# A change to a kernel

A Trainium2 kernel in Tile for eight cores. Each change is traced through the code before it is run; then its result is given, and at the end why.

## The inputs

From the reference program:

~~~python
kernel_name = 'mk_seq_postln_d1_jaxref_r4_feef26'
_drawn_inputs = setup_float32
def setup_float32(seed: int=0):
    np.random.seed(seed)
    _w = jnp.asarray
    def _L0_attn_setup():
        import jax, jax.numpy as jnp
        import numpy as np
        B, N, C = (8, 1024, 256)
        key = jax.random.key(0)
        k1, k2, k3 = jax.random.split(key, 3)
        x = jax.random.normal(k1, (B, N, C), dtype=jnp.float32)
        w_qkv = jax.random.normal(k2, (3 * C, C), dtype=jnp.float32) * C ** (-0.5)
        w_conv1 = jax.random.normal(k3, (C,), dtype=jnp.float32) * C ** (-0.5)
        return {'x': x, 'w_qkv': w_qkv, 'w_conv1': w_conv1}
    _L0_attn_in = _L0_attn_setup()
    def _L0_ffn_setup():
        import jax, jax.numpy as jnp
        import numpy as np
        D = 256
        H = 192
        E = 8
        K = 2
        NS = 2
        ROUTE_SCALE = 1.0
        def _gated_mlp(x, w1, w2):
            h = x @ w1.T
            y, g = jnp.split(h, 2, axis=-1)
            return y * jax.nn.silu(g) @ w2.T
        key = jax.random.key(0)
        ks = jax.random.split(key, 6)
        s = 0.02
        return {'x': jax.random.normal(ks[0], (2, 256, D), jnp.float32), 'gate_w': jax.random.normal(ks[1], (E, D), jnp.float32) * s, 'W1': jax.random.normal(ks[2], (E, 2 * H, D), jnp.float32) * s, 'W2': jax.random.normal(ks[3], (E, D, H), jnp.float32) * s, 'Ws1': jax.random.normal(ks[4], (2 * NS * H, D), jnp.float32) * s, 'Ws2': jax.random.normal(ks[5], (D, NS * H), jnp.float32) * s}
    _L0_ffn_in = _L0_ffn_setup()
    _d = {'L0_attn_x': _L0_attn_in['x'], 'L0_attn_w_qkv': _L0_attn_in['w_qkv'], 'L0_attn_w_conv1': _L0_attn_in['w_conv1'], 'L0_ffn_gate_w': _L0_ffn_in['gate_w'], 'L0_ffn_W1': _L0_ffn_in['W1'], 'L0_ffn_W2': _L0_ffn_in['W2'], 'L0_ffn_Ws1': _L0_ffn_in['Ws1'], 'L0_ffn_Ws2': _L0_ffn_in['Ws2']}
    _x0 = _d['L0_attn_x']
    _d['L0_attn_x'] = jax.random.normal(jax.random.fold_in(jax.random.key(0), 1), (2, 2048, 256), dtype=_x0.dtype)
    del _x0
    return _d
def setup_float32(seed=0):
    import zlib
    import numpy as np
    out = dict(_drawn_inputs(seed))
    spreads = {}
    factors = {'L0_ffn_gate_w': 8.0,
     'L0_ffn_W1': 8.0,
     'L0_ffn_W2': 8.0,
     'L0_ffn_Ws1': 2.875,
     'L0_ffn_Ws2': 2.794}
    for name, (base, spread) in spreads.items():
        noise = np.random.default_rng([zlib.crc32(name.encode()), seed]).standard_normal(out[name].shape)
        drawn = base * np.exp(spread * noise) if base else spread * noise
        out[name] = jnp.asarray(drawn.astype(out[name].dtype))
    for name, factor in factors.items():
        out[name] = (out[name] * factor).astype(out[name].dtype)
    return out
def setup_inputs():
    return {k: jnp.asarray(v).astype(jnp.bfloat16) for k, v in setup_float32(0).items()}
~~~

## The kernel

This version passes the check below.

~~~python
import ml_dtypes
import numpy as np
import concourse.tile as tile
from concourse import mybir
import concourse.bass as bass
import concourse.bass_isa as bass_isa
F32 = mybir.dt.float32
BF = mybir.dt.bfloat16
AF = mybir.ActivationFunctionType
ALU = mybir.AluOpType
AX = mybir.AxisListType
def input_shard_spec():
    return {
        "L0_attn_x": ("core_a", ("core_b", "hbm"), None),
        "L0_ffn_W1": (("core_a", "core_b"), None, "hbm"),
        "L0_ffn_W2": (("core_a", "core_b"), "hbm", None),
    }
def kernel(tc, ins, outs):
    nc = tc.nc
    x = ins["L0_attn_x"][:, :, :]
    wqkv = ins["L0_attn_w_qkv"][:, :]
    wc1 = ins["L0_attn_w_conv1"][:]
    gw = ins["L0_ffn_gate_w"]
    W1 = ins["L0_ffn_W1"]
    W2 = ins["L0_ffn_W2"]
    Ws1 = ins["L0_ffn_Ws1"][:, :]
    Ws2 = ins["L0_ffn_Ws2"][:, :]
    out = outs[0][:, :, :]
    NB = -1.0e30
    EPS = 1e-5
    tblnp = np.zeros((8, 16, 16), np.float32)
    selbnp = np.zeros((8, 16, 128), ml_dtypes.bfloat16)
    for c in range(8):
        for r in range(16):
            selbnp[c, r, :] = 1.0 if (r // 8) == (c // 4) else 0.0
            tblnp[c, r, 8 + r // 2] = 1.0
            for q in range(8):
                tblnp[c, r, q] = 0.0 if (q // 4) == (c // 4) else NB
    tbl_d = nc.inline_tensor(tblnp, name="own_sel_table")
    selb_d = nc.inline_tensor(selbnp, name="own_selb_table")
    selnp = np.zeros((8, 4, 128), ml_dtypes.bfloat16)
    for p in range(4):
        selnp[2 * p, p, :64] = 1.0
        selnp[2 * p + 1, p, 64:] = 1.0
    selp_d = nc.inline_tensor(selnp, name="own_selp_table")
    id_d = nc.inline_tensor(np.eye(128).astype(ml_dtypes.bfloat16), name="own_ident")
    from contextlib import ExitStack
    es = ExitStack()
    with es:
        cst = es.enter_context(tc.tile_pool(name="cst", bufs=1))
        wk = es.enter_context(tc.tile_pool(name="wk", bufs=4))
        pbig = es.enter_context(tc.tile_pool(name="pbig", bufs=4, space=bass.MemoryType.PSUM))
        pz = es.enter_context(tc.tile_pool(name="pz", bufs=1, space=bass.MemoryType.PSUM))
        psm = es.enter_context(tc.tile_pool(name="psm", bufs=2, space=bass.MemoryType.PSUM))
        x_sb = cst.tile([128, 4, 256], BF, name="x_sb")
        nc.sync.dma_start(out=x_sb[:], in_=x.flatten().rearrange("(p i d) -> p i d", p=128, i=4))
        wq = cst.tile([128, 6, 256], BF, name="wq")
        wqv = wqkv.rearrange("(k p) d -> p k d", p=128)
        nc.scalar.dma_start(out=wq[:, 0:2, :], in_=wqv[:, 0:2, :])
        cw = cst.tile([128, 2], BF, name="cw")
        nc.scalar.dma_start(out=cw[:], in_=wc1.rearrange("(k p) -> p k", p=128))
        ident = cst.tile([128, 128], BF, name="ident")
        nc.sync.dma_start(out=ident[:], in_=id_d[:, :])
        nc.sync.dma_start(out=wq[:, 2:6, :], in_=wqv[:, 2:6, :])
        pid = nc.gpsimd.partition_id()
        tbl = cst.tile([16, 16], F32, name="tbl")
        nc.gpsimd.dma_start(out=tbl[:], in_=tbl_d[:, :, :][bass.ds(pid, 1), :, :].rearrange("o r f -> (o r) f"))
        selb = cst.tile([16, 128], BF, name="selb")
        nc.gpsimd.dma_start(out=selb[:], in_=selb_d[:, :, :][bass.ds(pid, 1), :, :].rearrange("o r f -> (o r) f"))
        w1n = cst.tile([128, 2, 384], BF, name="w1n")
        for e in range(2):
            nc.sync.dma_start(out=w1n[64 * e:64 * e + 64, :, :], in_=W1[e, :, :].rearrange("(s p j) d -> p s (j d)", s=2, p=64))
        w2n = cst.tile([128, 2, 192], BF, name="w2n")
        nc.sync.dma_start(out=w2n[:], in_=W2[:, :, :].rearrange("e p h -> p e h"))
        ws1n = cst.tile([128, 2, 768], BF, name="ws1n")
        nc.sync.dma_start(out=ws1n[:], in_=Ws1.rearrange("(s p j) d -> p s (j d)", s=2, p=128))
        gwn = cst.tile([8, 256], BF, name="gwn")
        nc.sync.dma_start(out=gwn[:], in_=gw[:, :])
        selp = cst.tile([8, 4, 128], BF, name="selp")
        nc.sync.dma_start(out=selp[:], in_=selp_d[:, :, :])
        ws2n = cst.tile([128, 2, 384], BF, name="ws2n")
        nc.sync.dma_start(out=ws2n[:], in_=Ws2.rearrange("(k p) h -> p k h", p=128))
        nc.scalar.preload_act_table_set("natural_log_exp_and_others")
        recv1 = cst.tile([16, 2, 256], BF, name="recv1")
        w1all = cst.tile([128, 8, 768], BF, name="w1all")
        w2all = cst.tile([128, 8, 384], BF, name="w2all")
        recvm = cst.tile([16, 8, 1], F32, name="recvm")
        recva = cst.tile([16, 2, 257], BF, name="recva")
        every = cst.tile([128, 8, 4, 256], BF, name="every")
        cc = es.enter_context(tc.collective(
            replica_groups=[list(range(8))],
            shared_outs=[recv1[:], recvm[:], recva[:], every[:], w1all[:], w2all[:]], sems=10))
        ET = mybir.EngineType
        es.enter_context(tc.manual_schedule(engines={ET.PE, ET.Activation, ET.DVE, ET.Pool}))
        ones = cst.tile([128, 128], BF, name="ones")
        nc.vector.memset(ones[:], 1.0)
        nhalf = cst.tile([128, 1], F32, name="nhalf")
        nc.vector.memset(nhalf[:], -0.5)
        dum = cst.tile([128, 1], F32, name="dum")
        nc.gpsimd.partition_all_reduce(dum[:], nhalf[:], 128, bass_isa.ReduceOp.max)
        def evac(dst, src, eng):
            if eng == "v":
                nc.vector.tensor_copy(dst, src)
            else:
                nc.scalar.copy(dst, src)
        def transposes(dst, blocks, eng):
            n = len(blocks)
            pt = pbig.tile([128, n, 128], BF, name="big")
            for i, b in enumerate(blocks):
                nc.tensor.transpose(pt[:, i, :b.shape[0]], b, ident[:b.shape[0], :b.shape[0]])
            evac(dst, pt[:], eng)
        xT = cst.tile([128, 2, 512], BF, name="xT")
        xc = cst.tile([128, 4, 256], BF, name="xc")
        xcT = cst.tile([128, 2, 512], BF, name="xcT")
        wkT = cst.tile([128, 2, 2, 128], BF, name="wkT")
        wvT = cst.tile([128, 2, 2, 128], BF, name="wvT")
        gwT = cst.tile([128, 2, 8], BF, name="gwT")
        ws1T = cst.tile([128, 2, 768], BF, name="ws1T")
        ws2T = cst.tile([128, 2, 384], BF, name="ws2T")
        w1m = cst.tile([128, 768], BF, name="w1m")
        w2m = cst.tile([128, 384], BF, name="w2m")
        def w1b(p, k, j, s):
            c = (3 * s + j) * 128
            return ws1T[:, k, c:c + 128] if p == 4 else w1all[:, 2 * p + k, c:c + 128]
        def w2b(p, j):
            c = 128 * j
            return ws2T[:, :, c:c + 128] if p == 4 else w2all[:, 2 * p:2 * p + 2, c:c + 128]
        yq = cst.tile([128, 15, 512], BF, name="yq")
        order = [4, 0, 1, 2, 3]
        def u_xT(k, eng):
            transposes(xT[:, k, :].rearrange("p (b c) -> p b c", c=128), [x_sb[:, i, 128 * k:128 * k + 128] for i in range(4)], eng)
        def u_xcT(k, eng):
            transposes(xcT[:, k, :].rearrange("p (b c) -> p b c", c=128), [xc[:, i, 128 * k:128 * k + 128] for i in range(4)], eng)
        def u_wq(dst, off, eng):
            transposes(dst[:].rearrange("p a b c -> p (a b) c"),
                       [wq[:, off + kc, 128 * kd:128 * kd + 128] for kd in range(2) for kc in range(2)], eng)
        def u_ws1(kd, eng):
            transposes(ws1T[:, kd, :].rearrange("p (b q) -> p b q", q=128),
                       [ws1n[:, s, 256 * j + 128 * kd:256 * j + 128 * kd + 128] for s in range(2) for j in range(3)], eng)
        def u_ws2(eng):
            transposes(ws2T[:].rearrange("p k (j d) -> p (k j) d", j=3),
                       [ws2n[:, kd, :].rearrange("p (q j) -> p q j", j=3)[:, :, j] for kd in range(2) for j in range(3)], eng)
        def u_w1(s, eng):
            transposes(w1m[:, 384 * s:384 * s + 384].rearrange("p (b q) -> p b q", q=128),
                       [w1n[:, s, 128 * j:128 * j + 128] for j in range(3)], eng)
        def u_w2(eng):
            transposes(w2m[:].rearrange("p (j d) -> p j d", j=3),
                       [w2n[:].rearrange("p e (q j) -> p e q j", j=3)[:, :, :, j] for j in range(3)], eng)
        def u_y(n, eng):
            p, j = order[n // 3], n % 3
            yp = pbig.tile([128, 512], F32, name="big")
            for k in range(2):
                nc.tensor.matmul(yp[:], lhsT=w1b(p, k, j, 0), rhs=xcT[:, k, :], start=(k == 0), stop=(k == 1))
            evac(yq[:, n, :], yp[:], eng)
        sumg = cst.tile([128, 8], F32, name="sumg")
        nmean = cst.tile([128, 4], F32, name="nmean")
        mv1 = cst.tile([128, 4, 2], F32, name="mv1")
        xg = cst.tile([128, 4, 8], F32, name="xg")
        wvm = cst.tile([128, 2, 2], BF, name="wvm")
        def u_gw():
            gps = pbig.tile([128, 2, 8], BF, name="big")
            for k in range(2):
                nc.tensor.transpose(gps[:, k, :], gwn[:, 128 * k:128 * k + 128], ident[:8, :8])
            nc.vector.tensor_copy(gwT[:], gps[:])
        def u_xg():
            xg_ps = pbig.tile([128, 5, 8], F32, name="big")
            for i in range(4):
                for k in range(2):
                    nc.tensor.matmul(xg_ps[:, i, :], lhsT=xT[:, k, 128 * i:128 * i + 128], rhs=gwT[:, k, :], start=(k == 0), stop=(k == 1))
            for k in range(2):
                nc.tensor.matmul(xg_ps[:, 4, :], lhsT=ones[:], rhs=gwT[:, k, :], start=(k == 0), stop=(k == 1))
            nc.vector.tensor_copy(sumg[:], xg_ps[:, 4, :])
            for i in range(4):
                nc.vector.scalar_tensor_tensor(out=xg[:, i, :], in0=sumg[:], scalar=nmean[:, i:i + 1], in1=xg_ps[:, i, :],
                                               op0=ALU.mult, op1=ALU.add)
        ws = cst.tile([128, 2], F32, name="wvs")
        def u_wv():
            pt = pbig.tile([128, 2, 2, 128], BF, name="big")
            for kd in range(2):
                for kc in range(2):
                    nc.tensor.transpose(pt[:, kd, kc, :], wq[:, 4 + kc, 128 * kd:128 * kd + 128], ident[:])
            for kd in range(2):
                nc.scalar.activation(wvT[:, kd, :, :], pt[:, kd, :, :], AF.Copy, accum_out=ws[:, kd:kd + 1])
        def u_wvm():
            nc.vector.tensor_scalar(wvm[:, :, 0:1], ws[:].unsqueeze(2), 1.0 / 256.0, None, op0=ALU.mult)
            nc.vector.scalar_tensor_tensor(out=wvm[:, :, 1:2], in0=ws[:].unsqueeze(2), scalar=1.0 / 256.0, in1=wvm[:, :, 0:1],
                                           op0=ALU.mult, op1=ALU.subtract)
        units = []
        def add(f, *a):
            units.append((f, a))
        add(u_ws1, 0, "a"); add(u_ws1, 1, "a"); add(u_gw); add(u_ws2, "a")
        add(u_xcT, 0, "a"); add(u_xcT, 1, "a"); add(u_wvm)
        for n in range(15):
            add(u_y, n, "v" if n == 9 else "a")
            if n == 5:
                add(u_xg)
        def fill(n):
            for _ in range(n):
                if units:
                    f, a = units.pop(0)
                    f(*a)
        ub = psm.tile([128, 256], F32, name="sm")
        for k in range(2):
            nc.tensor.matmul(ub[:], lhsT=cw[:, k:k + 1].to_broadcast([128, 128]), rhs=wq[:, k, :], start=(k == 0), stop=(k == 1))
        agent = cst.tile([128, 4], F32, name="agent")
        scr = cst.tile([128, 4, 256], F32, name="scr")
        for i in range(4):
            nc.vector.tensor_tensor_reduce(out=scr[:, i, :], in0=x_sb[:, i, :], in1=ub[:], scale=1.0 / 16.0, scalar=0.0,
                                           op0=ALU.mult, op1=ALU.add, accum_out=agent[:, i:i + 1])
        u_xT(0, "a")
        u_xT(1, "a")
        u_wq(wkT, 2, "a")
        u_w1(0, "a")
        u_w1(1, "a")
        u_w2("a")
        agb = cst.tile([128, 4, 2], BF, name="agb")
        nc.vector.tensor_copy(agb[:, :, 0:1], agent[:].unsqueeze(2))
        nc.vector.tensor_tensor(out=agb[:, :, 1:2], in0=agent[:].unsqueeze(2), in1=agb[:, :, 0:1], op=ALU.subtract)
        scol_ps = psm.tile([128, 2], F32, name="sm")
        for k in range(2):
            for h in range(2):
                for i in range(4):
                    nc.tensor.matmul(scol_ps[:, k:k + 1], lhsT=x_sb[:, i, 128 * k:128 * k + 128], rhs=agb[:, i, h:h + 1],
                                     start=(i == 0 and h == 0), stop=(i == 3 and h == 1))
        st1 = cst.tile([128, 4, 6], F32, name="st1")
        nc.vector.bn_stats(st1[:, 0, :], x_sb[:, 0, :])
        scol = cst.tile([128, 2, 2], BF, name="scol")
        nc.vector.tensor_copy(scol[:, :, 0:1], scol_ps[:].unsqueeze(2))
        nc.vector.tensor_tensor(out=scol[:, :, 1:2], in0=scol_ps[:].unsqueeze(2), in1=scol[:, :, 0:1], op=ALU.subtract)
        nc.vector.bn_stats(st1[:, 1, :], x_sb[:, 1, :])
        klp = psm.tile([2, 256], F32, name="sm")
        for k in range(2):
            nc.tensor.matmul(klp[:], lhsT=scol[:, k, :], rhs=wkT[:, k, :, :].rearrange("p a b -> p (a b)"), start=(k == 0), stop=(k == 1))
        kl_sb = cst.tile([2, 2, 256], BF, name="kl_sb")
        nc.vector.tensor_copy(kl_sb[:, 0, :], klp[:])
        nc.vector.tensor_tensor(out=kl_sb[:, 1, :], in0=klp[:], in1=kl_sb[:, 0, :], op=ALU.subtract)
        inc1 = cc.remote_dma_broadcast_einops(recv1[:], kl_sb[:], remote_sem=cc.sems[0], repeat="R p h f -> S (R p) h f")
        cc.wait_inc(cc.sems[0], inc1, acquire=[recv1[:]])
        for g in range(2):
            sl = slice(384 * g, 384 * g + 384)
            incw = cc.remote_dma_broadcast_einops(w1all[:, :, sl], w1m[:, sl], remote_sem=cc.sems[(7, 9)[g]], repeat="R p f -> S p R f")
            cc.wait_inc(cc.sems[(7, 9)[g]], incw, acquire=[w1all[:, :, sl]])
        incw2 = cc.remote_dma_broadcast_einops(w2all[:], w2m[:], remote_sem=cc.sems[8], repeat="R p f -> S p R f")
        cc.wait_inc(cc.sems[8], incw2, acquire=[w2all[:]])
        for i in range(2, 4):
            nc.vector.bn_stats(st1[:, i, :], x_sb[:, i, :])
        for i in range(4):
            nc.vector.bn_aggr(mv1[:, i, :], st1[:, i, :])
        nc.vector.tensor_scalar(nmean[:].unsqueeze(2), mv1[:, :, 0:1], -1.0, None, op0=ALU.mult)
        vxe = cst.tile([128, 4], F32, name="vxe")
        nc.vector.tensor_scalar(vxe[:].unsqueeze(2), mv1[:, :, 1:2], EPS, None, op0=ALU.add)
        for i in range(4):
            nc.vector.tensor_scalar(xc[:, i, :], x_sb[:, i, :], mv1[:, i, 0:1], None, op0=ALU.subtract)
        u_wv()
        fill(4)
        kl = psm.tile([128, 256], F32, name="sm")
        for h in range(2):
            nc.tensor.matmul(kl[:], lhsT=selb[:], rhs=recv1[:, h, :], start=(h == 0), stop=(h == 1))
        klc = pz.tile([128, 2], F32, name="z0")
        for k in range(2):
            for h in range(2):
                nc.tensor.matmul(klc[:, k:k + 1], lhsT=recv1[:, h, 128 * k:128 * k + 128], rhs=selb[:, 0:1], start=(h == 0), stop=(h == 1))
        nkm = cst.tile([128, 1], F32, name="nkm")
        nc.vector.tensor_reduce(out=nkm[:], in_=kl[:], axis=AX.X, op=ALU.max, negate=True)
        ecol = cst.tile([128, 2], F32, name="ecol")
        nc.scalar.activation(ecol[:], klc[:], AF.Exp, bias=nkm[:], scale=1.0)
        eb = cst.tile([128, 256], F32, name="eb")
        esum = cst.tile([128, 1], F32, name="esum")
        nc.scalar.activation(eb[:], kl[:], AF.Exp, bias=nkm[:], scale=1.0, accum_out=esum[:])
        ecb = cst.tile([128, 2, 2], BF, name="ecb")
        nc.vector.tensor_copy(ecb[:, :, 0:1], ecol[:].unsqueeze(2))
        nc.vector.tensor_tensor(out=ecb[:, :, 1:2], in0=ecol[:].unsqueeze(2), in1=ecb[:, :, 0:1], op=ALU.subtract)
        fill(3)
        kh = [(k, h) for k in range(2) for h in range(2)]
        b_ps = psm.tile([128, 2], F32, name="sm")
        for kd in range(2):
            for n, (k, h) in enumerate(kh):
                nc.tensor.matmul(b_ps[:, kd:kd + 1], lhsT=wq[:, 4 + k, 128 * kd:128 * kd + 128], rhs=ecb[:, k, h:h + 1], start=(n == 0), stop=(n == 3))
        bb = cst.tile([128, 2, 2], BF, name="bb")
        nc.vector.tensor_copy(bb[:, :, 0:1], b_ps[:].unsqueeze(2))
        nc.vector.tensor_tensor(out=bb[:, :, 1:2], in0=b_ps[:].unsqueeze(2), in1=bb[:, :, 0:1], op=ALU.subtract)
        rin = cst.tile([128, 1], F32, name="rin")
        nc.vector.reciprocal(rin[:], esum[:])
        fill(2)
        l_ps = psm.tile([128, 4], F32, name="sm")
        for i in range(4):
            for n, (k, h) in enumerate(kh):
                nc.tensor.matmul(l_ps[:, i:i + 1], lhsT=xT[:, k, 128 * i:128 * i + 128], rhs=bb[:, k, h:h + 1], start=(n == 0), stop=(n == 3))
        lm = cst.tile([128, 1], F32, name="lm")
        nc.vector.tensor_reduce(out=lm[:], in_=l_ps[:], axis=AX.X, op=ALU.max)
        gm = cst.tile([128, 1], F32, name="gm")
        nc.gpsimd.partition_all_reduce(gm[:], lm[:], 128, bass_isa.ReduceOp.max)
        nlm = cst.tile([128, 1], F32, name="nlm")
        nc.vector.tensor_scalar(nlm[:], gm[:], rin[:], -1.0, op0=ALU.mult, op1=ALU.mult)
        pf = cst.tile([128, 4], F32, name="pf")
        nc.scalar.activation(pf[:], l_ps[:], AF.Exp, bias=nlm[:], scale=rin[:])
        pc = cst.tile([128, 4, 2], BF, name="pc")
        nc.vector.tensor_copy(pc[:, :, 0:1], pf[:].unsqueeze(2))
        nc.vector.tensor_tensor(out=pc[:, :, 1:2], in0=pf[:].unsqueeze(2), in1=pc[:, :, 0:1], op=ALU.subtract)
        incm = cc.remote_dma_broadcast_einops(recvm[:], nlm[0:16, :], remote_sem=cc.sems[1], repeat="R p f -> S p R f")
        cc.wait_inc(cc.sems[1], incm, acquire=[recvm[:]])
        fill(4)
        yps = psm.tile([2, 257], F32, name="sm")
        for i in range(4):
            nc.tensor.matmul(yps[:, 0:256], lhsT=pc[:, i, :], rhs=x_sb[:, i, :], start=(i == 0), stop=(i == 3))
        for i in range(4):
            nc.tensor.matmul(yps[:, 256:257], lhsT=pc[:, i, :], rhs=ones[:, 0:1], start=(i == 0), stop=(i == 3))
        avs = cst.tile([2, 2, 257], BF, name="avs")
        nc.vector.tensor_copy(avs[:, 0, :], yps[:])
        nc.vector.tensor_tensor(out=avs[:, 1, :], in0=yps[:], in1=avs[:, 0, :], op=ALU.subtract)
        inca = cc.remote_dma_broadcast_einops(recva[:], avs[:], remote_sem=cc.sems[2], repeat="R p h f -> S (R p) h f")
        cc.wait_inc(cc.sems[2], inca, acquire=[recva[:]])
        fill(3)
        mm = cst.tile([16, 8], F32, name="mm")
        nc.vector.scalar_tensor_tensor(out=mm[:], in0=recvm[:].rearrange("p r o -> p (r o)"), scalar=-1.0, in1=tbl[:, 0:8], op0=ALU.mult, op1=ALU.add)
        nM = cst.tile([16, 1], F32, name="nM")
        nc.vector.tensor_reduce(out=nM[:], in_=mm[:], axis=AX.X, op=ALU.max, negate=True)
        wall = cst.tile([16, 8], F32, name="wall")
        nc.scalar.activation(wall[:], mm[:], AF.Exp, bias=nM[:], scale=1.0)
        wown = cst.tile([16, 1], F32, name="wown")
        scr8 = cst.tile([16, 8], F32, name="scr8")
        nc.vector.tensor_tensor_reduce(out=scr8[:], in0=wall[:], in1=tbl[:, 8:16], scale=1.0, scalar=0.0,
                                       op0=ALU.mult, op1=ALU.add, accum_out=wown[:])
        wob = cst.tile([16, 2], BF, name="wob")
        nc.vector.tensor_copy(wob[:, 0:1], wown[:])
        nc.vector.tensor_tensor(out=wob[:, 1:2], in0=wown[:], in1=wob[:, 0:1], op=ALU.subtract)
        fill(3)
        yc_ps = psm.tile([128, 3], F32, name="sm")
        wr = ((0, 0), (0, 1), (1, 0))
        for n, (a, h) in enumerate(wr):
            nc.tensor.matmul(yc_ps[:, 2:3], lhsT=wob[:, a:a + 1].to_broadcast([16, 128]), rhs=recva[:, h, 256:257], start=(n == 0), stop=(n == 2))
        for k in range(2):
            for n, (a, h) in enumerate(wr):
                nc.tensor.matmul(yc_ps[:, k:k + 1], lhsT=recva[:, h, 128 * k:128 * k + 128], rhs=wob[:, a:a + 1], start=(n == 0), stop=(n == 2))
        rtot = cst.tile([128, 1], F32, name="rtot")
        nc.vector.reciprocal(rtot[:], yc_ps[:, 2:3])
        yb = cst.tile([128, 2, 2], BF, name="yb")
        nc.vector.tensor_scalar(yb[:, :, 0:1], yc_ps[:, 0:2].unsqueeze(2), rtot[:], None, op0=ALU.mult)
        nc.vector.scalar_tensor_tensor(out=yb[:, :, 1:2], in0=yc_ps[:, 0:2].unsqueeze(2), scalar=rtot[:], in1=yb[:, :, 0:1],
                                       op0=ALU.mult, op1=ALU.subtract)
        fill(1)
        ac_ps = psm.tile([128, 4], F32, name="sm")
        av_ps = pz.tile([128, 256], F32, name="z1")
        km = [(k, h, m) for k in range(2) for h, m in ((0, 0), (0, 1), (1, 0))]
        for n, (k, h, m) in enumerate(km):
            nc.tensor.matmul(ac_ps[:, 2:3], lhsT=yb[:, k, h:h + 1].to_broadcast([128, 128]), rhs=wvm[:, k, m:m + 1], start=(n == 0), stop=(n == 5))
        for c in range(2):
            for n, (k, h) in enumerate(kh):
                nc.tensor.matmul(ac_ps[:, c:c + 1], lhsT=wvT[:, k, c, :], rhs=yb[:, k, h:h + 1], start=(n == 0), stop=(n == 3))
        for n, (k, h) in enumerate(kh):
            nc.tensor.matmul(av_ps[:], lhsT=yb[:, k, h:h + 1].to_broadcast([128, 128]),
                             rhs=wvT[:, k, :, :].rearrange("p a b -> p (a b)"), start=(n == 0), stop=(n == 3))
        amean = cst.tile([128, 1], F32, name="amean")
        nc.vector.tensor_copy(amean[:], ac_ps[:, 2:3])
        avcol = cst.tile([128, 2], F32, name="avcol")
        nc.vector.tensor_scalar(avcol[:], ac_ps[:, 0:2], amean[:], None, op0=ALU.subtract)
        avcb = cst.tile([128, 2, 2], BF, name="avcb")
        nc.vector.tensor_copy(avcb[:, :, 0:1], avcol[:].unsqueeze(2))
        nc.vector.tensor_tensor(out=avcb[:, :, 1:2], in0=avcol[:].unsqueeze(2), in1=avcb[:, :, 0:1], op=ALU.subtract)
        sta = cst.tile([128, 6], F32, name="sta")
        nc.vector.bn_stats(sta[:], av_ps[:])
        mva = cst.tile([128, 2], F32, name="mva")
        nc.vector.bn_aggr(mva[:], sta[:])
        avhl = cst.tile([128, 2, 256], BF, name="avhl")
        nc.scalar.copy(avhl[:, 0, :], av_ps[:])
        fill(1)
        q_ps = psm.tile([128, 12], F32, name="sm")
        for i in range(4):
            for n, (k, h) in enumerate(kh):
                nc.tensor.matmul(q_ps[:, i:i + 1], lhsT=xT[:, k, 128 * i:128 * i + 128], rhs=avcb[:, k, h:h + 1], start=(n == 0), stop=(n == 3))
        for n, (k, h) in enumerate(kh):
            nc.tensor.matmul(q_ps[:, 4:12], lhsT=avcb[:, k, h:h + 1].to_broadcast([128, 128]), rhs=gwT[:, k, :], start=(n == 0), stop=(n == 3))
        var = cst.tile([128, 4], F32, name="var")
        nc.vector.scalar_tensor_tensor(out=var[:], in0=q_ps[:, 0:4], scalar=2.0 / 256.0, in1=vxe[:], op0=ALU.mult, op1=ALU.add)
        lnv = cst.tile([128, 4], F32, name="lnv")
        nc.scalar.activation(lnv[:], var[:], AF.Ln, bias=mva[:, 1:2], scale=1.0)
        R = cst.tile([128, 4], F32, name="R")
        nc.scalar.activation(R[:], lnv[:], AF.Exp, scale=-0.5)
        lg = cst.tile([128, 4, 8], F32, name="lg")
        xga = cst.tile([128, 4, 8], F32, name="xga")
        m8 = cst.tile([128, 4, 8], F32, name="m8")
        nc.vector.tensor_tensor(out=xga[:], in0=xg[:], in1=q_ps[:, 4:12].unsqueeze(1).to_broadcast([128, 4, 8]), op=ALU.add)
        nc.vector.tensor_tensor(out=avhl[:, 1, :], in0=av_ps[:], in1=avhl[:, 0, :], op=ALU.subtract)
        cy_ps = psm.tile([128, 15], F32, name="sm")
        def f_cy(n0, n1):
            for n in range(n0, n1):
                p, j = order[n // 3], n % 3
                for m, (k, h) in enumerate(kh):
                    nc.tensor.matmul(cy_ps[:, n:n + 1], lhsT=w1b(p, k, j, 0), rhs=avcb[:, k, h:h + 1], start=(m == 0), stop=(m == 3))
        fill(100)
        f_cy(0, 9)
        dg = cst.tile([128, 4, 128], BF, name="dg")
        for i in range(4):
            if i % 2:
                nc.scalar.activation(dg[:, i, :], ident[:], AF.Copy, scale=R[:, i:i + 1])
            else:
                nc.vector.tensor_scalar(dg[:, i, :], ident[:], R[:, i:i + 1], None, op0=ALU.mult)
        rb_ps = psm.tile([128, 512], F32, name="sm")
        nc.tensor.matmul(rb_ps[:], lhsT=ones[:], rhs=dg[:].rearrange("p i t -> p (i t)"), start=True, stop=True)
        f_cy(9, 15)
        cy = cst.tile([128, 15], F32, name="cy")
        nc.vector.tensor_tensor(out=lg[:], in0=xga[:], in1=R[:].unsqueeze(2).to_broadcast([128, 4, 8]), op=ALU.mult)
        for i in range(4):
            nc.vector.max(out=m8[:, i, :], in_=lg[:, i, :])
        df = cst.tile([128, 4, 8], F32, name="df")
        nc.vector.tensor_tensor(out=df[:], in0=lg[:], in1=m8[:, :, 0:1].to_broadcast([128, 4, 8]), op=ALU.subtract)
        ex = cst.tile([128, 4, 8], F32, name="ex")
        nc.scalar.activation(ex[:], df[:], AF.Exp)
        Wball = cst.tile([128, 5, 512], BF, name="Wball")
        nc.scalar.copy(Wball[:, 0, :], rb_ps[:])
        x1T = cst.tile([128, 2, 512], BF, name="x1T")
        ADDY = (3, 4, 5, 6, 7, 8, 9, 10)
        def x1half(h):
            for k in range(2):
                nc.vector.scalar_tensor_tensor(out=x1T[:, k, 256 * h:256 * h + 256], in0=xcT[:, k, 256 * h:256 * h + 256],
                                               scalar=avcol[:, k:k + 1], in1=rb_ps[:, 256 * h:256 * h + 256], op0=ALU.add, op1=ALU.mult)
        nc.vector.tensor_copy(cy[:], cy_ps[:])
        x1half(0)
        def yadd(*ns):
            for n in ns:
                nc.scalar.activation(yq[:, n, :], yq[:, n, :], AF.Identity, bias=cy[:, n:n + 1], scale=1.0)
        zp = [pz.tile([128, 2, 256], F32, name=f"z{h}") for h in range(2)]
        sw_t = {}
        a_t = {}
        gp_t = {}
        def f_g(h, ns):
            gp = pbig.tile([128, 2, 256], F32, name="big")
            for m, n in enumerate(ns):
                p, j = order[n // 3], n % 3
                for k in range(2):
                    nc.tensor.matmul(gp[:, m, :], lhsT=w1b(p, k, j, 1), rhs=x1T[:, k, 256 * h:256 * h + 256], start=(k == 0), stop=(k == 1))
            s = wk.tile([128, 2, 256], BF, name="s")
            L = len(ns)
            nc.scalar.activation(s[:, :L, :], gp[:, :L, :], AF.Silu)
            gp_t[h, ns] = s
        def f_a(h, ns, eng):
            s = gp_t[h, ns]
            L = len(ns)
            sw = wk.tile([128, 2, 256], BF, name="sw")
            w0, w1 = ns[0] // 3, ns[-1] // 3
            wb = Wball[:, w0:w1 + 1, 256 * h:256 * h + 256]
            if w0 == w1 and L == 2:
                wb = wb.to_broadcast([128, 2, 256])
            e = nc.gpsimd if eng == "p" else nc.vector
            e.tensor_tensor(out=sw[:, :L, :], in0=s[:, :L, :], in1=wb, op=ALU.mult)
            a = wk.tile([128, 2, 256], BF, name="a")
            if all(n in ADDY for n in ns):
                nc.vector.tensor_tensor(out=a[:, :L, :], in0=yq[:, ns[0]:ns[0] + L, 256 * h:256 * h + 256], in1=sw[:, :L, :], op=ALU.mult)
                a_t[h, ns] = a
                return
            for m, n in enumerate(ns):
                nc.vector.scalar_tensor_tensor(out=a[:, m, :], in0=yq[:, n, 256 * h:256 * h + 256], scalar=cy[:, n:n + 1], in1=sw[:, m, :],
                                               op0=ALU.add, op1=ALU.mult)
            a_t[h, ns] = a
        def f_z(h, ns):
            a = a_t[h, ns]
            for m, n in enumerate(ns):
                p, j = order[n // 3], n % 3
                for i in range(2):
                    nc.tensor.matmul(zp[h][:, i, :].rearrange("p (k d) -> p k d", k=2), lhsT=a[:, m, 128 * i:128 * i + 128],
                                     rhs=w2b(p, j),
                                     start=False, stop=(n == 14), skip_group_check=True)
        def f_res(h):
            for i in range(2):
                for m, r in enumerate((x_sb[:, 2 * h + i, :], avhl[:, 0, :], avhl[:, 1, :])):
                    nc.tensor.matmul(zp[h][:, i, :], lhsT=dg[:, 2 * h + i, :], rhs=r, start=(i == 0 and m == 0), stop=False, skip_group_check=True)
        msk = cst.tile([128, 4, 8], F32, name="msk")
        sme = cst.tile([128, 4], F32, name="sme")
        rse = cst.tile([128, 4], F32, name="rse")
        wm = cst.tile([128, 4, 8], F32, name="wm")
        wd = cst.tile([128, 4, 8], BF, name="wd")
        wt = cst.tile([8, 512], BF, name="wt")
        def gate1():
            nc.vector.tensor_reduce(out=sme[:], in_=ex[:], axis=AX.X, op=ALU.add)
            nc.vector.reciprocal(rse[:], sme[:])
            nc.vector.tensor_tensor(out=rse[:], in0=rse[:], in1=R[:], op=ALU.mult)
            nc.vector.tensor_tensor(out=msk[:], in0=lg[:], in1=m8[:, :, 1:2].to_broadcast([128, 4, 8]), op=ALU.is_ge)
            nc.vector.tensor_tensor(out=wm[:], in0=ex[:], in1=msk[:], op=ALU.mult)
            nc.vector.tensor_tensor(out=wd[:], in0=wm[:], in1=rse[:].unsqueeze(2).to_broadcast([128, 4, 8]), op=ALU.mult)
        def gate2():
            wt_ps = psm.tile([8, 512], BF, name="sm")
            for i in range(4):
                nc.tensor.transpose(wt_ps[:, 128 * i:128 * i + 128], wd[:, i, :], ident[:])
            nc.vector.tensor_copy(wt[:], wt_ps[:])
        def gate3(p, eng):
            wb_ps = psm.tile([128, 512], F32, name="sm")
            nc.tensor.matmul(wb_ps[:], lhsT=selp[:, p, :], rhs=wt[:], start=True, stop=True)
            evac(Wball[:, 1 + p, :], wb_ps[:], eng)
        t_st = cst.tile([128, 4, 6], F32, name="st2")
        mv2 = cst.tile([128, 4, 2], F32, name="mv2")
        ve2 = cst.tile([128, 4], F32, name="ve2")
        r2 = cst.tile([128, 4], F32, name="r2")
        nmr = cst.tile([128, 4], F32, name="nmr")
        mine = cst.tile([128, 4, 256], BF, name="mine")
        outv = out.rearrange("b n d -> (b n d)").rearrange("(r p i d) -> p r i d", r=8, p=128, i=4)
        def ln_stats(h):
            for i in (2 * h, 2 * h + 1):
                nc.vector.bn_stats(t_st[:, i, :], zp[h][:, i % 2, :])
            for i in (2 * h, 2 * h + 1):
                nc.vector.bn_aggr(mv2[:, i, :], t_st[:, i, :])
            nc.vector.tensor_scalar(ve2[:, 2 * h:2 * h + 2].unsqueeze(2), mv2[:, 2 * h:2 * h + 2, 1:2], EPS, None, op0=ALU.add)
        def ln_pow(h):
            sl = slice(2 * h, 2 * h + 2)
            nc.gpsimd.tensor_tensor(out=r2[:, sl], in0=ve2[:, sl], in1=nhalf[:].to_broadcast([128, 2]), op=ALU.pow)
        def ln_out(h):
            sl = slice(2 * h, 2 * h + 2)
            if h:
                nc.vector.tensor_scalar(mine[:, 2, :], zp[1][:, 0, :], mv2[:, 2, 0:1], r2[:, 2:3], op0=ALU.subtract, op1=ALU.mult)
            nc.vector.scalar_tensor_tensor(out=nmr[:, sl].unsqueeze(2), in0=mv2[:, sl, 0:1], scalar=-1.0, in1=r2[:, sl].unsqueeze(2), op0=ALU.mult, op1=ALU.mult)
            for i in (2 * h, 2 * h + 1):
                if i != 2:
                    nc.scalar.activation(mine[:, i, :], zp[h][:, i % 2, :], AF.Identity, bias=nmr[:, i:i + 1], scale=r2[:, i:i + 1])
        def ln_send(h):
            for i in (2 * h, 2 * h + 1):
                inc = cc.remote_dma_broadcast_einops(every[:, :, i, :], mine[:, i, :], remote_sem=cc.sems[3 + i], repeat="R p f -> S p R f")
                cc.wait_inc(cc.sems[3 + i], inc, acquire=[every[:, :, i, :]])
                nc.sync.dma_start(out=outv[:, :, i, :], in_=every[:, :, i, :])
        G = [(0, (0, 1)), (0, (2,)), (1, (0, 1)), (1, (2,))]
        for h in range(2):
            for n in range(3, 15, 2):
                G.append((h, (n, n + 1)))
        f_res(0)
        f_g(*G[0])
        gate1()
        x1half(1)
        f_g(*G[1])
        f_a(*G[0], "p")
        f_res(1)
        gate2()
        f_g(*G[2])
        f_a(*G[1], "p")
        gate3(0, "a")
        f_g(*G[3])
        f_z(*G[0])
        gate3(1, "a")
        f_a(*G[2], "p")
        yadd(3, 4)
        f_z(*G[1])
        gate3(2, "a")
        f_g(*G[4])
        f_a(*G[3], "p")
        f_z(*G[2])
        gate3(3, "a")
        yadd(5, 6)
        f_g(*G[5])
        for t in range(3, len(G)):
            if t == 10:
                ln_stats(0)
            if t == 12:
                ln_out(0)
            if 6 <= t + 3 < len(G):
                f_g(*G[t + 3])
            if t == 4:
                yadd(7, 8)
            if t == 5:
                yadd(9, 10)
            if t + 1 < len(G):
                f_a(*G[t + 1], "v" if t % 4 == 2 else "p")
            if t == 11:
                ln_pow(0)
            if t == 13:
                ln_send(0)
            f_z(*G[t])
        ln_stats(1)
        ln_pow(1)
        ln_out(1)
        ln_send(1)
~~~

## The check

Each version is built for the chip and then run in the instruction-level simulator with its race detector on. The run must end, and the outputs must be finite and agree with the reference within bounds. A version can fail by a data race, a semaphore race, a deadlock, NaN or inf, wrong values, a read of memory that it has not written, or a refusal by the build. The simulator fills memory that was never written with NaN and refuses most reads of bytes that still belong to an earlier tile. Tile gives a tile its slot at its first write; tiles of one tag take their slots in the order in which the code first writes them, while other ready work may be reordered; a deadlock over slots is found when the kernel is built.

## Change 1, to the kernel above

~~~diff
--- before.py
+++ after.py
@@ -53,20 +53,15 @@
         pz = es.enter_context(tc.tile_pool(name="pz", bufs=1, space=bass.MemoryType.PSUM))
         psm = es.enter_context(tc.tile_pool(name="psm", bufs=2, space=bass.MemoryType.PSUM))
         x_sb = cst.tile([128, 4, 256], BF, name="x_sb")
-        nc.sync.dma_start(out=x_sb[:], in_=x.flatten().rearrange("(p i d) -> p i d", p=128, i=4))
         wq = cst.tile([128, 6, 256], BF, name="wq")
         wqv = wqkv.rearrange("(k p) d -> p k d", p=128)
-        nc.scalar.dma_start(out=wq[:, 0:2, :], in_=wqv[:, 0:2, :])
+        nc.sync.dma_start(out=wq[:, 0:2, :], in_=wqv[:, 0:2, :])
+        nc.sync.dma_start(out=x_sb[:], in_=x.flatten().rearrange("(p i d) -> p i d", p=128, i=4))
         cw = cst.tile([128, 2], BF, name="cw")
         nc.scalar.dma_start(out=cw[:], in_=wc1.rearrange("(k p) -> p k", p=128))
         ident = cst.tile([128, 128], BF, name="ident")
         nc.sync.dma_start(out=ident[:], in_=id_d[:, :])
         nc.sync.dma_start(out=wq[:, 2:6, :], in_=wqv[:, 2:6, :])
-        pid = nc.gpsimd.partition_id()
-        tbl = cst.tile([16, 16], F32, name="tbl")
-        nc.gpsimd.dma_start(out=tbl[:], in_=tbl_d[:, :, :][bass.ds(pid, 1), :, :].rearrange("o r f -> (o r) f"))
-        selb = cst.tile([16, 128], BF, name="selb")
-        nc.gpsimd.dma_start(out=selb[:], in_=selb_d[:, :, :][bass.ds(pid, 1), :, :].rearrange("o r f -> (o r) f"))
         w1n = cst.tile([128, 2, 384], BF, name="w1n")
         for e in range(2):
             nc.sync.dma_start(out=w1n[64 * e:64 * e + 64, :, :], in_=W1[e, :, :].rearrange("(s p j) d -> p s (j d)", s=2, p=64))
@@ -92,12 +87,20 @@
             shared_outs=[recv1[:], recvm[:], recva[:], every[:], w1all[:], w2all[:]], sems=10))
         ET = mybir.EngineType
         es.enter_context(tc.manual_schedule(engines={ET.PE, ET.Activation, ET.DVE, ET.Pool}))
-        ones = cst.tile([128, 128], BF, name="ones")
+        ones = cst.tile([128, 512], BF, name="ones")
         nc.vector.memset(ones[:], 1.0)
         nhalf = cst.tile([128, 1], F32, name="nhalf")
         nc.vector.memset(nhalf[:], -0.5)
         dum = cst.tile([128, 1], F32, name="dum")
         nc.gpsimd.partition_all_reduce(dum[:], nhalf[:], 128, bass_isa.ReduceOp.max)
+        pid = nc.gpsimd.partition_id()
+        tbl = cst.tile([16, 16], F32, name="tbl")
+        nc.gpsimd.dma_start(out=tbl[:], in_=tbl_d[:, :, :][bass.ds(pid, 1), :, :].rearrange("o r f -> (o r) f"))
+        selb = cst.tile([16, 128], BF, name="selb")
+        nc.gpsimd.dma_start(out=selb[:], in_=selb_d[:, :, :][bass.ds(pid, 1), :, :].rearrange("o r f -> (o r) f"))
+        warm = pz.tile([128, 512], F32, name="z1")
+        for i in range(6):
+            nc.tensor.matmul(warm[:], lhsT=ones[:, 0:128], rhs=ones[:], start=True, stop=True)
         def evac(dst, src, eng):
             if eng == "v":
                 nc.vector.tensor_copy(dst, src)
@@ -168,7 +171,7 @@
                 for k in range(2):
                     nc.tensor.matmul(xg_ps[:, i, :], lhsT=xT[:, k, 128 * i:128 * i + 128], rhs=gwT[:, k, :], start=(k == 0), stop=(k == 1))
             for k in range(2):
-                nc.tensor.matmul(xg_ps[:, 4, :], lhsT=ones[:], rhs=gwT[:, k, :], start=(k == 0), stop=(k == 1))
+                nc.tensor.matmul(xg_ps[:, 4, :], lhsT=ones[:, 0:128], rhs=gwT[:, k, :], start=(k == 0), stop=(k == 1))
             nc.vector.tensor_copy(sumg[:], xg_ps[:, 4, :])
             for i in range(4):
                 nc.vector.scalar_tensor_tensor(out=xg[:, i, :], in0=sumg[:], scalar=nmean[:, i:i + 1], in1=xg_ps[:, i, :],
@@ -188,12 +191,9 @@
         units = []
         def add(f, *a):
             units.append((f, a))
-        add(u_ws1, 0, "a"); add(u_ws1, 1, "a"); add(u_gw); add(u_ws2, "a")
-        add(u_xcT, 0, "a"); add(u_xcT, 1, "a"); add(u_wvm)
+        add(u_ws2, "a")
         for n in range(15):
-            add(u_y, n, "v" if n == 9 else "a")
-            if n == 5:
-                add(u_xg)
+            add(u_y, n, "v" if n in (7, 8) else "a")
         def fill(n):
             for _ in range(n):
                 if units:
@@ -210,9 +210,7 @@
         u_xT(0, "a")
         u_xT(1, "a")
         u_wq(wkT, 2, "a")
-        u_w1(0, "a")
-        u_w1(1, "a")
-        u_w2("a")
+        u_wv()
         agb = cst.tile([128, 4, 2], BF, name="agb")
         nc.vector.tensor_copy(agb[:, :, 0:1], agent[:].unsqueeze(2))
         nc.vector.tensor_tensor(out=agb[:, :, 1:2], in0=agent[:].unsqueeze(2), in1=agb[:, :, 0:1], op=ALU.subtract)
@@ -222,12 +220,14 @@
                 for i in range(4):
                     nc.tensor.matmul(scol_ps[:, k:k + 1], lhsT=x_sb[:, i, 128 * k:128 * k + 128], rhs=agb[:, i, h:h + 1],
                                      start=(i == 0 and h == 0), stop=(i == 3 and h == 1))
+        u_w1(0, "a")
         st1 = cst.tile([128, 4, 6], F32, name="st1")
         nc.vector.bn_stats(st1[:, 0, :], x_sb[:, 0, :])
+        nc.vector.bn_stats(st1[:, 1, :], x_sb[:, 1, :])
         scol = cst.tile([128, 2, 2], BF, name="scol")
         nc.vector.tensor_copy(scol[:, :, 0:1], scol_ps[:].unsqueeze(2))
         nc.vector.tensor_tensor(out=scol[:, :, 1:2], in0=scol_ps[:].unsqueeze(2), in1=scol[:, :, 0:1], op=ALU.subtract)
-        nc.vector.bn_stats(st1[:, 1, :], x_sb[:, 1, :])
+        nc.vector.bn_stats(st1[:, 2, :], x_sb[:, 2, :])
         klp = psm.tile([2, 256], F32, name="sm")
         for k in range(2):
             nc.tensor.matmul(klp[:], lhsT=scol[:, k, :], rhs=wkT[:, k, :, :].rearrange("p a b -> p (a b)"), start=(k == 0), stop=(k == 1))
@@ -236,23 +236,30 @@
         nc.vector.tensor_tensor(out=kl_sb[:, 1, :], in0=klp[:], in1=kl_sb[:, 0, :], op=ALU.subtract)
         inc1 = cc.remote_dma_broadcast_einops(recv1[:], kl_sb[:], remote_sem=cc.sems[0], repeat="R p h f -> S (R p) h f")
         cc.wait_inc(cc.sems[0], inc1, acquire=[recv1[:]])
+        u_w1(1, "a")
+        u_w2("a")
         for g in range(2):
             sl = slice(384 * g, 384 * g + 384)
             incw = cc.remote_dma_broadcast_einops(w1all[:, :, sl], w1m[:, sl], remote_sem=cc.sems[(7, 9)[g]], repeat="R p f -> S p R f")
             cc.wait_inc(cc.sems[(7, 9)[g]], incw, acquire=[w1all[:, :, sl]])
         incw2 = cc.remote_dma_broadcast_einops(w2all[:], w2m[:], remote_sem=cc.sems[8], repeat="R p f -> S p R f")
         cc.wait_inc(cc.sems[8], incw2, acquire=[w2all[:]])
-        for i in range(2, 4):
-            nc.vector.bn_stats(st1[:, i, :], x_sb[:, i, :])
+        nc.vector.bn_stats(st1[:, 3, :], x_sb[:, 3, :])
         for i in range(4):
             nc.vector.bn_aggr(mv1[:, i, :], st1[:, i, :])
         nc.vector.tensor_scalar(nmean[:].unsqueeze(2), mv1[:, :, 0:1], -1.0, None, op0=ALU.mult)
+        u_ws1(0, "a")
+        for i in range(4):
+            if i < 2:
+                nc.vector.tensor_scalar(xc[:, i, :], x_sb[:, i, :], nmean[:, i:i + 1], None, op0=ALU.add)
+            else:
+                nc.scalar.activation(xc[:, i, :], x_sb[:, i, :], AF.Identity, bias=nmean[:, i:i + 1], scale=1.0)
         vxe = cst.tile([128, 4], F32, name="vxe")
         nc.vector.tensor_scalar(vxe[:].unsqueeze(2), mv1[:, :, 1:2], EPS, None, op0=ALU.add)
-        for i in range(4):
-            nc.vector.tensor_scalar(xc[:, i, :], x_sb[:, i, :], mv1[:, i, 0:1], None, op0=ALU.subtract)
-        u_wv()
-        fill(4)
+        u_ws1(1, "a")
+        u_gw()
+        u_xcT(0, "a")
+        u_xcT(1, "a")
         kl = psm.tile([128, 256], F32, name="sm")
         for h in range(2):
             nc.tensor.matmul(kl[:], lhsT=selb[:], rhs=recv1[:, h, :], start=(h == 0), stop=(h == 1))
@@ -270,7 +277,8 @@
         ecb = cst.tile([128, 2, 2], BF, name="ecb")
         nc.vector.tensor_copy(ecb[:, :, 0:1], ecol[:].unsqueeze(2))
         nc.vector.tensor_tensor(out=ecb[:, :, 1:2], in0=ecol[:].unsqueeze(2), in1=ecb[:, :, 0:1], op=ALU.subtract)
-        fill(3)
+        fill(2)
+        u_wvm()
         kh = [(k, h) for k in range(2) for h in range(2)]
         b_ps = psm.tile([128, 2], F32, name="sm")
         for kd in range(2):
@@ -281,7 +289,7 @@
         nc.vector.tensor_tensor(out=bb[:, :, 1:2], in0=b_ps[:].unsqueeze(2), in1=bb[:, :, 0:1], op=ALU.subtract)
         rin = cst.tile([128, 1], F32, name="rin")
         nc.vector.reciprocal(rin[:], esum[:])
-        fill(2)
+        fill(1)
         l_ps = psm.tile([128, 4], F32, name="sm")
         for i in range(4):
             for n, (k, h) in enumerate(kh):
@@ -299,7 +307,7 @@
         nc.vector.tensor_tensor(out=pc[:, :, 1:2], in0=pf[:].unsqueeze(2), in1=pc[:, :, 0:1], op=ALU.subtract)
         incm = cc.remote_dma_broadcast_einops(recvm[:], nlm[0:16, :], remote_sem=cc.sems[1], repeat="R p f -> S p R f")
         cc.wait_inc(cc.sems[1], incm, acquire=[recvm[:]])
-        fill(4)
+        fill(3)
         yps = psm.tile([2, 257], F32, name="sm")
         for i in range(4):
             nc.tensor.matmul(yps[:, 0:256], lhsT=pc[:, i, :], rhs=x_sb[:, i, :], start=(i == 0), stop=(i == 3))
@@ -310,7 +318,7 @@
         nc.vector.tensor_tensor(out=avs[:, 1, :], in0=yps[:], in1=avs[:, 0, :], op=ALU.subtract)
         inca = cc.remote_dma_broadcast_einops(recva[:], avs[:], remote_sem=cc.sems[2], repeat="R p h f -> S (R p) h f")
         cc.wait_inc(cc.sems[2], inca, acquire=[recva[:]])
-        fill(3)
+        fill(2)
         mm = cst.tile([16, 8], F32, name="mm")
         nc.vector.scalar_tensor_tensor(out=mm[:], in0=recvm[:].rearrange("p r o -> p (r o)"), scalar=-1.0, in1=tbl[:, 0:8], op0=ALU.mult, op1=ALU.add)
         nM = cst.tile([16, 1], F32, name="nM")
@@ -324,7 +332,8 @@
         wob = cst.tile([16, 2], BF, name="wob")
         nc.vector.tensor_copy(wob[:, 0:1], wown[:])
         nc.vector.tensor_tensor(out=wob[:, 1:2], in0=wown[:], in1=wob[:, 0:1], op=ALU.subtract)
-        fill(3)
+        fill(2)
+        u_xg()
         yc_ps = psm.tile([128, 3], F32, name="sm")
         wr = ((0, 0), (0, 1), (1, 0))
         for n, (a, h) in enumerate(wr):
@@ -376,18 +385,23 @@
         nc.scalar.activation(lnv[:], var[:], AF.Ln, bias=mva[:, 1:2], scale=1.0)
         R = cst.tile([128, 4], F32, name="R")
         nc.scalar.activation(R[:], lnv[:], AF.Exp, scale=-0.5)
-        lg = cst.tile([128, 4, 8], F32, name="lg")
         xga = cst.tile([128, 4, 8], F32, name="xga")
         m8 = cst.tile([128, 4, 8], F32, name="m8")
+        df = cst.tile([128, 4, 8], F32, name="df")
+        dfr = cst.tile([128, 4, 8], F32, name="dfr")
+        msk = cst.tile([128, 4, 8], F32, name="msk")
         nc.vector.tensor_tensor(out=xga[:], in0=xg[:], in1=q_ps[:, 4:12].unsqueeze(1).to_broadcast([128, 4, 8]), op=ALU.add)
-        nc.vector.tensor_tensor(out=avhl[:, 1, :], in0=av_ps[:], in1=avhl[:, 0, :], op=ALU.subtract)
+        for i in range(4):
+            nc.vector.max(out=m8[:, i, :], in_=xga[:, i, :])
+        nc.vector.tensor_tensor(out=df[:], in0=xga[:], in1=m8[:, :, 0:1].to_broadcast([128, 4, 8]), op=ALU.subtract)
+        nc.vector.tensor_tensor(out=msk[:], in0=xga[:], in1=m8[:, :, 1:2].to_broadcast([128, 4, 8]), op=ALU.is_ge)
         cy_ps = psm.tile([128, 15], F32, name="sm")
         def f_cy(n0, n1):
             for n in range(n0, n1):
                 p, j = order[n // 3], n % 3
                 for m, (k, h) in enumerate(kh):
                     nc.tensor.matmul(cy_ps[:, n:n + 1], lhsT=w1b(p, k, j, 0), rhs=avcb[:, k, h:h + 1], start=(m == 0), stop=(m == 3))
-        fill(100)
+        fill(1)
         f_cy(0, 9)
         dg = cst.tile([128, 4, 128], BF, name="dg")
         for i in range(4):
@@ -396,25 +410,22 @@
             else:
                 nc.vector.tensor_scalar(dg[:, i, :], ident[:], R[:, i:i + 1], None, op0=ALU.mult)
         rb_ps = psm.tile([128, 512], F32, name="sm")
-        nc.tensor.matmul(rb_ps[:], lhsT=ones[:], rhs=dg[:].rearrange("p i t -> p (i t)"), start=True, stop=True)
+        nc.tensor.matmul(rb_ps[:], lhsT=ones[:, 0:128], rhs=dg[:].rearrange("p i t -> p (i t)"), start=True, stop=True)
+        nc.vector.tensor_tensor(out=dfr[:], in0=df[:], in1=R[:].unsqueeze(2).to_broadcast([128, 4, 8]), op=ALU.mult)
+        ex = cst.tile([128, 4, 8], F32, name="ex")
+        nc.scalar.activation(ex[:], dfr[:], AF.Exp)
+        nc.vector.tensor_tensor(out=avhl[:, 1, :], in0=av_ps[:], in1=avhl[:, 0, :], op=ALU.subtract)
+        cy = cst.tile([128, 15], F32, name="cy")
+        fill(100)
         f_cy(9, 15)
-        cy = cst.tile([128, 15], F32, name="cy")
-        nc.vector.tensor_tensor(out=lg[:], in0=xga[:], in1=R[:].unsqueeze(2).to_broadcast([128, 4, 8]), op=ALU.mult)
-        for i in range(4):
-            nc.vector.max(out=m8[:, i, :], in_=lg[:, i, :])
-        df = cst.tile([128, 4, 8], F32, name="df")
-        nc.vector.tensor_tensor(out=df[:], in0=lg[:], in1=m8[:, :, 0:1].to_broadcast([128, 4, 8]), op=ALU.subtract)
-        ex = cst.tile([128, 4, 8], F32, name="ex")
-        nc.scalar.activation(ex[:], df[:], AF.Exp)
         Wball = cst.tile([128, 5, 512], BF, name="Wball")
         nc.scalar.copy(Wball[:, 0, :], rb_ps[:])
         x1T = cst.tile([128, 2, 512], BF, name="x1T")
-        ADDY = (3, 4, 5, 6, 7, 8, 9, 10)
+        ADDY = (7, 8, 9, 10, 11, 12, 13, 14)
         def x1half(h):
             for k in range(2):
                 nc.vector.scalar_tensor_tensor(out=x1T[:, k, 256 * h:256 * h + 256], in0=xcT[:, k, 256 * h:256 * h + 256],
                                                scalar=avcol[:, k:k + 1], in1=rb_ps[:, 256 * h:256 * h + 256], op0=ALU.add, op1=ALU.mult)
-        nc.vector.tensor_copy(cy[:], cy_ps[:])
         x1half(0)
         def yadd(*ns):
             for n in ns:
@@ -464,7 +475,6 @@
             for i in range(2):
                 for m, r in enumerate((x_sb[:, 2 * h + i, :], avhl[:, 0, :], avhl[:, 1, :])):
                     nc.tensor.matmul(zp[h][:, i, :], lhsT=dg[:, 2 * h + i, :], rhs=r, start=(i == 0 and m == 0), stop=False, skip_group_check=True)
-        msk = cst.tile([128, 4, 8], F32, name="msk")
         sme = cst.tile([128, 4], F32, name="sme")
         rse = cst.tile([128, 4], F32, name="rse")
         wm = cst.tile([128, 4, 8], F32, name="wm")
@@ -474,7 +484,6 @@
             nc.vector.tensor_reduce(out=sme[:], in_=ex[:], axis=AX.X, op=ALU.add)
             nc.vector.reciprocal(rse[:], sme[:])
             nc.vector.tensor_tensor(out=rse[:], in0=rse[:], in1=R[:], op=ALU.mult)
-            nc.vector.tensor_tensor(out=msk[:], in0=lg[:], in1=m8[:, :, 1:2].to_broadcast([128, 4, 8]), op=ALU.is_ge)
             nc.vector.tensor_tensor(out=wm[:], in0=ex[:], in1=msk[:], op=ALU.mult)
             nc.vector.tensor_tensor(out=wd[:], in0=wm[:], in1=rse[:].unsqueeze(2).to_broadcast([128, 4, 8]), op=ALU.mult)
         def gate2():
@@ -519,30 +528,29 @@
         for h in range(2):
             for n in range(3, 15, 2):
                 G.append((h, (n, n + 1)))
-        f_res(0)
         f_g(*G[0])
         gate1()
+        f_res(0)
+        f_g(*G[1])
+        nc.vector.tensor_copy(cy[:], cy_ps[:])
+        gate2()
         x1half(1)
-        f_g(*G[1])
         f_a(*G[0], "p")
+        gate3(0, "a")
+        f_g(*G[2])
+        gate3(1, "a")
+        f_a(*G[1], "p")
+        f_g(*G[3])
+        gate3(2, "a")
         f_res(1)
-        gate2()
-        f_g(*G[2])
-        f_a(*G[1], "p")
-        gate3(0, "a")
-        f_g(*G[3])
         f_z(*G[0])
-        gate3(1, "a")
-        f_a(*G[2], "p")
-        yadd(3, 4)
+        f_g(*G[4])
+        gate3(3, "a")
+        f_a(*G[2], "v")
         f_z(*G[1])
-        gate3(2, "a")
-        f_g(*G[4])
-        f_a(*G[3], "p")
+        f_g(*G[5])
+        f_a(*G[3], "v")
         f_z(*G[2])
-        gate3(3, "a")
-        yadd(5, 6)
-        f_g(*G[5])
         for t in range(3, len(G)):
             if t == 10:
                 ln_stats(0)
@@ -550,12 +558,10 @@
                 ln_out(0)
             if 6 <= t + 3 < len(G):
                 f_g(*G[t + 3])
-            if t == 4:
-                yadd(7, 8)
-            if t == 5:
-                yadd(9, 10)
+            if t in (4, 5, 6, 7):
+                yadd(2 * t - 1, 2 * t)
             if t + 1 < len(G):
-                f_a(*G[t + 1], "v" if t % 4 == 2 else "p")
+                f_a(*G[t + 1], "v" if t in (6, 10, 13, 14) else "p")
             if t == 11:
                 ln_pow(0)
             if t == 13:
~~~

### Trace

1. Hunks in diff order.
 - Load order: `wq[:, 0:2]` moves to the sync queue ahead of `x_sb`. `pid`, `tbl` and `selb` move below `tc.collective` and `manual_schedule`.
 - `ones` becomes [128, 512]. A new `warm` tile in pz tag `z1` takes six matmuls. Readers of `ones[:]` get `[:, 0:128]`.
 - `units` shrinks to `u_ws2` plus fifteen `u_y`. `u_wv`, `u_w1`, `u_w2`, `u_ws1`, `u_gw`, `u_xcT`, `u_wvm` and `u_xg` become direct calls.
 - `bn_stats` calls are respread. `xc` comes from `nmean`, half of it on ScalarE. Fill counts change.
 - Gating works on `xga` in place of `lg`; `dfr` is new. The `avhl[:, 1]` subtract and the `cy` copy move later.
 - ADDY becomes 7..14. The tail around `f_g`, `gate*`, `f_res`, `f_a` and `f_z` is reordered, and the `yadd` trips and the "v"/"p" choice change.

2. Loads. `wq[:, 0:2]` and `wq[:, 2:6]` are disjoint and both precede any reader. `selb` is first read by the `kl` matmul and `tbl` by `mm`; both DMAs stand earlier, under the same tile names. `pid` is still made on gpsimd before its two `bass.ds(pid, 1)` uses. How the builder treats `partition_id()` inside a manually ordered Pool is not printed; nothing on the page forbids it. On Pool, the preceding all-reduce needs only `nhalf`, memset on DVE, so it cannot block.

3. Banks. pbig 4 + pz 2 (`z0`, `z1`) + psm 2 = 8 banks. `warm` is 512 fp32 = 2 KiB, exactly one bank, and uses the existing `z1` tag. Its operands are `ones[:, 0:128]` and `ones[:]`, written by the memset. Is a never-read tile a fault? `dum` is likewise written and never read. The next `z1` tile is `av_ps`, and its first matmul stands after all six warm ones on the PE queue. The Trainium skill's PSUM page says a `first_mm` matmul clears the bits of its bank and overwrites; `av_ps` starts with n == 0, so no warm value survives in `av_ps`.

4. `ones` widths. Besides the warm matmuls, the readers are `xg_ps[:, 4]` (0:128), `yps` (0:1) and `rb_ps` (0:128). No `lhsT=ones[:]` remains. Growth is 768 bytes per partition, which is small.

5. Units. There are 16: ws2, y0..y14. `fill(2)`: ws2, y0. `fill(1)`: y1. `fill(3)`: y2–y4. `fill(2)`: y5, y6. `fill(2)`: y7, y8. The two kept `fill(1)` calls: y9, y10. The new `fill(1)`: y11. `fill(100)`: y12–y14. All of `yq` is written. y0 needs `ws1T` and `xcT`, both produced before `kl`. y3 needs `w1all`, whose broadcasts and `wait_inc` are earlier.

6. Moved producers.
 - `ws` is written by `u_wv` after `u_wq` and read by `u_wvm` after `ecb`; `wvm` is read at `ac_ps`.
 - `gwT` comes from `u_gw`, before `u_xg` and `q_ps`.
 - `u_xg` reads `nmean` (much earlier) and writes `xg` before `xga`.
 - `u_w1(1)` and `u_w2` now follow the `recv1` exchange but precede the sends of `w1m` and `w2m`. Could cores deadlock there? Those units need only local weights, PE and ScalarE. Every core sends `kl_sb` first with no dependence on them.

7. `xc`. `nmean` is minus the mean, so adding it equals the old subtract. ScalarE's Identity with a [128,1] bias writes bf16 SBUF, which is legal. ScalarE runs the ws1(0) evacuation, xc2, xc3, ws1(1), xcT; PE transposes in the same relative order, so four pbig slots suffice.

8. Gating. R = exp(-0.5·ln var) is positive, so max and threshold on `xga` select the same experts as on `lg`, and (xga − m8₀)·R equals the old difference up to rounding. `m8` is filled by four `max` calls before `df` and `msk`. `dfr` is written before `ex`. No `lg` reader remains: the one in `gate1` is deleted and `msk` is declared earlier.

9. Does the middle order form a cycle? PE: y11, f_cy(0,9), `rb_ps`, y12–14, f_cy(9,15), f_g G0. DVE: xga..msk, dg0, dg2, dfr, avhl subtract, x1half(0), gate1. ScalarE: R, y11, dg1, dg3, ex, y12–14, Wball0, Silu G0. `ex` waits for `dfr`, which waits only for R and `df`. `rb_ps` waits for `dg`. No edge points backward.

10. ac A, q B, cy A, rb B. rb needs q's readers `var` and `xga`, both earlier on DVE. wt needs A, freed by the `cy` copy, which is placed before `gate2`. wb0 reads `wt`, so it comes after the wt copy, which frees A. DVE order is gate1, cy copy, wt copy, x1half(1); the wt copy waits for transposes that need only `wd` and A. So wb0 gets its slot. wb1, wb2 and wb3 take slots freed by the Wball0 copy and x1half(1) or by ScalarE evacuations. Closed by the placement of `nc.vector.tensor_copy(cy[:], cy_ps[:])`.

11. cy readers. The first is f_a G0, after that copy; `yadd` comes later still. f_cy columns share a bank, but each column's four matmuls finish before the next column starts, and starting clears bits, not data.

12. Accumulators. f_res(0) follows f_g G0 but precedes f_z G0; it reads `avhl[:, 1]`, written earlier on DVE. f_res(1) stands before f_z G2, the first h=1 product. In each, i=0, m=0 clears the bank's bits, so i=1's first write overwrites. `z1` is free once the moved avhl subtract has read `av_ps`, ahead of f_res(1).

13. wk slots. s of G4 reuses G0's, whose f_a is earlier; G5 reuses G1's, G6 (t=3) G2's. a of G4 (t=3) reuses G0's, after f_z G0. No wait on later code.

14. ADDY. G4 (3,4) and G5 (5,6) use the `cy` scalar and get no yadd. G6 (7,8) has f_a at t=5 and yadd at t=4; G7 at 6, yadd 5; G8 at 7, yadd 6; G9 (13,14) at 8, yadd 7. Each yadd covers 512 columns once, so G10–G15 match: G10 and G11 use `cy`, G12–G15 are already shifted. No double or missing addition. G9 needs Wball index 4, written by gate3(3) before the loop.

15. Tail. `ln_stats(0)` at t=10 follows f_z G9 at t=9. "v" at t = 6, 10, 13, 14 only selects DVE for an SBUF multiply, legal on either engine.

16. Weighing. No data, slot, value or hang fault emerged. The riskiest new access is `wt_ps` and the wb tiles taking cy's and rb's slots, closed by the `cy` copy before `gate2()` and the wt copy inside it. A small residue remains for `partition_id` under the manual schedule. The version is expected to pass.

Verdict before the run: it passes the check (chance of passing: 88 in 100).

### Result

The version passed the check.

## Why change 1 passed

A near version read memory that it had not written, or went out of bounds:

~~~text
concourse.bass_interp.WorkerFailure: Worker process crashed during simulation: 1 (exit code 1), 4 (exit code 1), 6 (exit code 1)
Worker 1 raised RuntimeError: Attempt to read data for sbuf tensor w1m_170 (id: 35) accessed memory that's uninitialized
(The other workers' errors are in this exception's `raised`, and on stderr.)
~~~

From that version to this one:

~~~diff
--- before.py
+++ after.py
@@ -237,4 +237,6 @@
         inc1 = cc.remote_dma_broadcast_einops(recv1[:], kl_sb[:], remote_sem=cc.sems[0], repeat="R p h f -> S (R p) h f")
         cc.wait_inc(cc.sems[0], inc1, acquire=[recv1[:]])
+        u_w1(1, "a")
+        u_w2("a")
         for g in range(2):
             sl = slice(384 * g, 384 * g + 384)
@@ -243,6 +245,4 @@
         incw2 = cc.remote_dma_broadcast_einops(w2all[:], w2m[:], remote_sem=cc.sems[8], repeat="R p f -> S p R f")
         cc.wait_inc(cc.sems[8], incw2, acquire=[w2all[:]])
-        u_w1(1, "a")
-        u_w2("a")
         nc.vector.bn_stats(st1[:, 3, :], x_sb[:, 3, :])
         for i in range(4):
~~~

The place that could most easily have broken is the source of the weight broadcasts. The change pulls `u_w1(1, "a")` and `u_w2("a")` out of their old spot and puts them after the `recv1` exchange. They are the only writers of `w1m[:, 384:768]` and `w2m`. The sends that follow read `w1m[:, sl]` with `sl = slice(384 * g, 384 * g + 384)`, and then `w2m[:]`. At g = 0 the bytes come from `u_w1(0, "a")`, placed after the `scol_ps` matmuls; at g = 1 they come from `u_w1(1, "a")`, which stands above the loop with only `u_w2("a")` between.

The near version differs only in having both calls below `incw2`. Its run stopped with `sbuf tensor w1m_170` "accessed memory that's uninitialized", which must be the g = 1 send: the two sends are the only readers of `w1m`, and columns 0 to 383 have their writer above. Its `w2m[:]` send would likewise precede its writer; no printed message names it, so the run does not show that.

The rule is from the code and the message: a dependency reaches only writers traced before the reader, so a send written above its producer does not wait for it. `cc.wait_inc` as used here only declares that the semaphore will gain a count and holds no engine; it orders this core's later accesses of `w1all` or `w2all`, not those of the source, so it cannot protect the source.

On a chip. No chip run of this version is shown, and a pass in the simulator leaves that open.

The trace in hindsight. Step 6 decided it: the two units "precede the sends of `w1m` and `w2m`", which is exactly what the near version lacked. Step 1 is false in one detail: `u_wv`, `u_w1` and `u_w2` do not become direct calls, since they were direct calls before the change and only move; the others it lists do leave `units`. The verdict does not rest on it. Step 16 ranked the `wt_ps` and wb slots as riskiest, while the near version shows the `w1m` source was the place a small move breaks. Step 2 left `partition_id()` under the manual Pool order to unprinted builder behaviour; the pass settles that this form builds and runs. Step 7's closing that "four pbig slots suffice" was argued only from relative order; the pass settles that no slot deadlock is found.

To carry over. When a change moves the units that fill a broadcast's source tile, check for each send, slice by slice, that the writer of those exact columns stands above it in the code; the wait declared for the receive buffer does not cover the source.
